# A change to a kernel

A Trainium2 kernel in raw Bass. Each change is traced through the code before it is run; then its result is given, and at the end why.

## The inputs

From the reference program:

~~~python
kernel_name = 'mk_conv_seq_d1_conv_nchw64_fd24cd'
_drawn_inputs = setup_inputs
def setup_inputs(seed: int = 0):
    np.random.seed(seed)
    _w = jnp.asarray
    def _rec_inputs():
        import jax
        import jax.numpy as jnp
        _gk = jax.random.key(seed)
        x = -7.109e-05 + 0.9999 * jax.random.normal(jax.random.fold_in(_gk, 1), (16, 64, 256, 256), jnp.float32)
        return x
    x = _rec_inputs()
    def _L0_conv_setup():
        import jax, jax.numpy as jnp
        import numpy as np
        C = 64
        RED = 16
        def _dwconv(x, w, b, pad):
            y = jax.lax.conv_general_dilated(x, w, window_strides=(1, 1), padding=[(pad, pad), (pad, pad)], dimension_numbers=('NCHW', 'OIHW', 'NCHW'), feature_group_count=x.shape[1])
            return y + b[None, :, None, None]
        key = jax.random.key(seed)
        ks = jax.random.split(key, 12)
        N, H, W = (16, 256, 256)
        s = 0.05
        return {'x': jax.random.normal(ks[0], (N, C, H, W), jnp.float32), 'w7': jax.random.normal(ks[1], (C, 1, 7, 7), jnp.float32) * s, 'b7': jax.random.normal(ks[2], (C,), jnp.float32) * s, 'w5': jax.random.normal(ks[3], (C, 1, 5, 5), jnp.float32) * s, 'b5': jax.random.normal(ks[4], (C,), jnp.float32) * s, 'w3': jax.random.normal(ks[5], (C, 1, 3, 3), jnp.float32) * s, 'b3': jax.random.normal(ks[6], (C,), jnp.float32) * s, 'fc1_w': jax.random.normal(ks[7], (C // RED, C), jnp.float32) * s, 'fc1_b': jax.random.normal(ks[8], (C // RED,), jnp.float32) * s, 'fc2_w': jax.random.normal(ks[9], (C, C // RED), jnp.float32) * s, 'fc2_b': jax.random.normal(ks[10], (C,), jnp.float32) * s, 'w1x1': jax.random.normal(ks[11], (C, C, 1, 1), jnp.float32) * s, 'b1x1': jnp.zeros((C,), jnp.float32)}
    _L0_conv_all = _L0_conv_setup()
    _L0_conv_in = {k: v for k, v in _L0_conv_all.items() if k in ('w7', 'b7', 'w5', 'b5', 'w3', 'b3', 'fc1_w', 'fc1_b', 'fc2_w', 'fc2_b', 'w1x1', 'b1x1', )}
    del _L0_conv_all
    return {
        "x": x,
        "L0_conv_w7": _L0_conv_in["w7"],
        "L0_conv_b7": _L0_conv_in["b7"],
        "L0_conv_w5": _L0_conv_in["w5"],
        "L0_conv_b5": _L0_conv_in["b5"],
        "L0_conv_w3": _L0_conv_in["w3"],
        "L0_conv_b3": _L0_conv_in["b3"],
        "L0_conv_fc1_w": _L0_conv_in["fc1_w"],
        "L0_conv_fc1_b": _L0_conv_in["fc1_b"],
        "L0_conv_fc2_w": _L0_conv_in["fc2_w"],
        "L0_conv_fc2_b": _L0_conv_in["fc2_b"],
        "L0_conv_w1x1": _L0_conv_in["w1x1"],
        "L0_conv_b1x1": _L0_conv_in["b1x1"],
    }
def setup_inputs(seed=0):
    import zlib
    import numpy as np
    out = dict(_drawn_inputs(seed))
    spreads = {'L0_conv_b1x1': (0.0, 0.1)}
    factors = {'L0_conv_b7': 5.465,
     'L0_conv_b5': 6.034,
     'L0_conv_b3': 5.224,
     'L0_conv_fc1_b': 64.0,
     'L0_conv_fc2_b': 8.0,
     'L0_conv_fc1_w': 8.0,
     'L0_conv_fc2_w': 8.0}
    for name, (base, spread) in spreads.items():
        noise = np.random.default_rng([zlib.crc32(name.encode()), seed]).standard_normal(out[name].shape)
        drawn = base * np.exp(spread * noise) if base else spread * noise
        out[name] = jnp.asarray(drawn.astype(out[name].dtype))
    for name, factor in factors.items():
        out[name] = (out[name] * factor).astype(out[name].dtype)
    return out
~~~

## The kernel

This version passes the check below.

~~~python
import concourse.bass as bass
from concourse import mybir
from contextlib import ExitStack
def conv_se_kernel(nc, x, w7, b7, w5, b5, w3, b3, fc1_w, fc1_b, fc2_w, fc2_b, w1x1, b1x1, out):
    f32 = mybir.dt.float32
    f32r = mybir.dt.float32r
    ALU = mybir.AluOpType
    ACT = mybir.ActivationFunctionType
    ds = bass.ds
    N, C, H, W = x.shape
    R = fc1_w.shape[0]
    KS = w7.shape[-1]
    PAD = KS // 2
    B32 = 32
    WO = B32 - (KS - 1)
    J = -(-W // WO)
    JT = W - (J - 1) * WO
    XW = (J - 1) * WO + B32
    GQ = 4
    KH = 2
    KK = H // GQ // KH
    K = KH * KK
    NC = 4
    DK = 3
    BANDS = DK * GQ
    HW2 = H * W // KH
    BLK = C // NC
    KKC = KK // BLK
    TILE = KKC * W
    CH = GQ * TILE
    P = 128
    STEPS = N * BLK
    zscr = nc.dram_tensor("z_scratch", (N, C, KH, GQ, KK, W), f32).ap()
    bscr = nc.dram_tensor("band_scratch", (C, B32, KS, WO), f32).ap()
    x_rows = x.rearrange("n c (h k g) w -> n g k (c h) w", h=KH, k=KK, g=GQ)
    z_rows = zscr.rearrange("n c h g k w -> n (g k) (c h) w")
    z_chan = zscr.rearrange("n c h g k w -> n (c h) g (k w)")
    b_chan = bscr.rearrange("c p a m -> p c (a m)")
    x_chan = x.rearrange("n c (h r) w -> n (c h) (r w)", h=KH)
    out_chan = out.rearrange("n c (h r) w -> n (c h) (r w)", h=KH)
    ctx = ExitStack()
    with ctx:
        def sb(name, shape, dt=f32):
            return ctx.enter_context(nc.sbuf_tensor(name, shape, dt))
        def pb(name, shape):
            return ctx.enter_context(nc.psum_tensor(name, shape, f32))
        def sem(name):
            return ctx.enter_context(nc.semaphore(name))
        xin = sb("xin", [P, 2, NC, KH, XW])
        xT = sb("xT", [P, 2, 2, J, K])
        hi = sb("hi", [P, 2, 2, 2, J, K + 2], f32r)
        lo = sb("lo", [P, 2, 2, 2, J, K + 2], f32r)
        wraw = sb("wraw", [B32, 2, NC, KS, WO])
        whi = sb("whi", [P, 2, NC, BANDS, B32], f32r)
        wlo = sb("wlo", [P, 2, NC, BANDS, B32], f32r)
        zt = sb("zt", [P, 2, KH, J, B32])
        zrow = sb("zrow", [P, 2, NC, KH, W])
        sum_a = sb("sum_a", [P, 2 * C])
        sum_b = sb("sum_b", [P, 2 * C])
        mixbuf = sb("mixbuf", [P, 3, 2, CH])
        zin, xres, oout = mixbuf[:, 0], mixbuf[:, 1], mixbuf[:, 2]
        zhi = sb("zhi", [P, CH], f32r)
        zlo = sb("zlo", [P, CH], f32r)
        bands = bass.AP(mixbuf, 0, [[3 * 2 * CH, P], [C * WO, 2], [WO, C], [1, WO]])
        w2 = sb("w2", [P, P])
        w2hi = sb("w2hi", [P, P], f32r)
        w2lo = sb("w2lo", [P, P], f32r)
        obias = sb("obias", [P, 1])
        cur = sb("cur", [P, C])
        mean = sb("mean", [C, 1])
        hid = sb("hid", [R, 1])
        gate = sb("gate", [P, 1])
        ident = sb("ident", [C, C])
        dup = sb("dup", [C, C, KH])
        taps = sb("taps", [KS * KS, 9, B32])
        even = sb("even", [P, C])
        half0 = sb("half0", [P, 1])
        half1 = sb("half1", [P, 1])
        ones = sb("ones", [P, 1])
        k7 = sb("k7", [C, KS, KS])
        k5 = sb("k5", [C, 5, 5])
        k3 = sb("k3", [C, 3, 3])
        bdw = sb("bdw", [C, 3])
        vecs = sb("vecs", [C, 3])
        vecd = sb("vecd", [P, 3])
        kT = sb("kT", [KS * KS, C])
        fc1s = sb("fc1s", [R, C])
        fc1b = sb("fc1b", [R, 1])
        fc1T = sb("fc1T", [C, P])
        fc2s = sb("fc2s", [C, R])
        fc2T = sb("fc2T", [R, P])
        w1s = sb("w1s", [C, C])
        w1d = sb("w1d", [C, C, KH])
        wbase = sb("wbase", [P, C, KH])
        ps_conv = pb("ps_conv", [P, 2, KH, 512])
        ps_mix = pb("ps_mix", [P, 2, 512])
        ps_se = pb("ps_se", [P, 512])
        params_loaded = sem("params_loaded")
        consts_made = sem("consts_made")
        pads_zeroed = sem("pads_zeroed")
        kern_summed = sem("kern_summed")
        bias_summed = sem("bias_summed")
        small_mm = sem("small_mm")
        small_copied = sem("small_copied")
        band_mm = sem("band_mm")
        band_copied_act = sem("band_copied_act")
        band_copied_dve = sem("band_copied_dve")
        band_stored = sem("band_stored")
        x_loaded = [sem("x_loaded0"), sem("x_loaded1")]
        w_loaded = [sem("w_loaded0"), sem("w_loaded1")]
        xT_done = sem("xT_done")
        hi_done = sem("hi_done")
        lo_done = sem("lo_done")
        whi_done = sem("whi_done")
        wlo_done = sem("wlo_done")
        wlo_copied = sem("wlo_copied")
        conv_done = sem("conv_done")
        zt_done = sem("zt_done")
        zrow_done = sem("zrow_done")
        z_stored = [sem("z_stored0"), sem("z_stored1")]
        z_loaded = [sem("z_loaded0"), sem("z_loaded1")]
        res_loaded = [sem("res_loaded0"), sem("res_loaded1")]
        zhi_done = sem("zhi_done")
        zlo_done = sem("zlo_done")
        mix_done = sem("mix_done")
        out_done = sem("out_done")
        out_stored = [sem("out_stored0"), sem("out_stored1")]
        cur_done = sem("cur_done")
        se_sum = sem("se_sum")
        mean_done = sem("mean_done")
        se_fc1 = sem("se_fc1")
        hid_done = sem("hid_done")
        se_fc2 = sem("se_fc2")
        gate_done = sem("gate_done")
        w2_done = sem("w2_done")
        w2hi_done = sem("w2hi_done")
        w2lo_done = sem("w2lo_done")
        se_bias = sem("se_bias")
        obias_done = sem("obias_done")
        def need(eng, s, v):
            if not isinstance(v, int) or v > 0:
                eng.wait_ge(s, v)
        def run(engine, step):
            def block(b, conv, first=False, last=False):
                step(b * BLK, 0, b - 1, conv, True, 0, 2)
                if first:
                    step(b * BLK + 1, 1, b - 1, conv, True, 1, 2)
                    step(b * BLK + 2, 2, b - 1, conv, True, 2, 2)
                with engine.Fori(1 if first else 0, BLK // 2 - (2 if last else 1)) as pair:
                    for s in (1, 2):
                        q = 2 * pair + s
                        step(b * BLK + q, q, b - 1, conv, True, s, 2)
                if last:
                    step(b * BLK + BLK - 3, BLK - 3, b - 1, conv, True, 1, 2)
                    step(b * BLK + BLK - 2, BLK - 2, b - 1, conv, True, 2, 1)
                step(b * BLK + BLK - 1, BLK - 1, b - 1, conv, True, BLK - 1, 0 if last else 2)
            step(0, 0, -1, True, False, 0, 2)
            step(1, 1, -1, True, False, 1, 2)
            with engine.Fori(1, BLK // 2) as pair:
                step(2 * pair, 2 * pair, -1, True, False, 2, 2)
                step(2 * pair + 1, 2 * pair + 1, -1, True, False, 1, 2)
            block(1, True, first=True)
            with engine.Fori(2, N - 1) as b:
                block(b, True)
            block(N - 1, True, last=True)
            block(N, False)
        def blocks(w, g, par):
            return w[B32 * g:B32 * g + B32, par, :, GQ - g:GQ - g + KS, 0:WO]
        def piece(q):
            cols = PIECES[q][2] - PIECES[q][1]
            return ps_conv[:, q % 4 // 2, q % 2, 0:cols * C].rearrange("p (m c) -> p c m", c=C)
        PIECES = [(e, m, min(m + 8, WO)) for e in range(2) for m in range(0, WO, 8)]
        block_ = ctx.enter_context(nc.Block())
        @block_.sync
        def _(sp):
            col = lambda v: v.rearrange("(c a) -> c a", a=1)
            for dst, src in ((k7[:, :, :], w7[:, 0]), (k5[:, :, :], w5[:, 0]), (k3[:, :, :], w3[:, 0]),
                             (bdw[:, 0:1], col(b7)), (bdw[:, 1:2], col(b5)), (bdw[:, 2:3], col(b3)),
                             (vecs[:, 1:2], col(b1x1)), (vecs[:, 2:3], col(fc2_b)),
                             (fc1s[:, :], fc1_w), (fc1b[:, :], col(fc1_b)), (fc2s[:, :], fc2_w),
                             (w1s[:, :], w1x1[:, :, 0, 0])):
                sp.dma_start(dst, src).then_inc(params_loaded, 16)
            def load_x(n, q, par):
                for g in (0, 2, 1, 3):
                    sp.dma_start(xin[B32 * g:B32 * g + B32, par, :, :, PAD:PAD + W].rearrange("p c h w -> p (c h) w"),
                                 x_rows[n, g, :, ds(q * NC * KH, NC * KH), :]
                                 ).then_inc(x_loaded[par], 16)
            def load_w(q, par):
                sp.dma_start(wraw[:, par].rearrange("p c a m -> p c (a m)"),
                             b_chan[:, ds(q * NC, NC), :]).then_inc(w_loaded[par], 16)
            load_x(0, 0, 0)
            load_x(0, 1, 1)
            b_taps = bscr.rearrange("c p a m -> a p c m")
            for dy in range(KS):
                e, r = dy // GQ, dy % GQ
                if r == 0:
                    sp.wait_ge(band_copied_act, 2 * e + 2)
                    sp.wait_ge(band_copied_dve, 2 * e + 2)
                sp.dma_start(b_taps[dy], bands[B32 * r:B32 * r + B32, e]).then_inc(band_stored, 16)
            sp.wait_ge(band_stored, KS * 16)
            load_w(0, 0)
            load_w(1, 1)
            def load_z(n, tau, s, par):
                need(sp, zhi_done, 2 * tau - 2)
                need(sp, zlo_done, 2 * tau - 2)
                sp.dma_start(zin[:, par].rearrange("p (g a) -> p g a", g=GQ),
                             z_chan[n, :, :, ds(s * TILE, TILE)]).then_inc(z_loaded[par], 16)
            def load_res(n, tau, s, par):
                need(sp, out_done, 4 * tau - 4)
                sp.dma_start(xres[:, par], x_chan[n, :, ds(s * CH, CH)]).then_inc(res_loaded[par], 16)
            def step(t, q, n, conv, mix, s, left):
                par = s % 2
                if conv and left == 2:
                    n2, q2, done = (t + 2) // BLK, (t + 2) % BLK, t + 1
                    if not isinstance(t, int):
                        n2, q2, done = sp.snap(n2), sp.snap(q2), sp.snap(done)
                    sp.wait_ge(xT_done, 4 * t + 4)
                    load_x(n2, q2, par)
                    sp.wait_ge(wlo_done, done)
                    load_w(q2, par)
                if mix:
                    tau = t - BLK
                    if s == 0:
                        sp.wait_ge(z_stored[0], 16 * (t // 2))
                        sp.wait_ge(z_stored[1], 16 * (t // 2))
                        load_z(n, tau, 0, 0)
                        load_res(n, tau, 0, 0)
                    if s < BLK - 1:
                        load_z(n, tau + 1, q + 1, 1 - par)
                        load_res(n, tau + 1, q + 1, 1 - par)
                if conv:
                    sp.wait_ge(zrow_done, 8 * t + 8)
                    sp.dma_start(z_rows[n + 1, :, ds(q * NC * KH, NC * KH), :],
                                 zrow[:, par].rearrange("p c h w -> p (c h) w")).then_inc(z_stored[par], 16)
                if mix:
                    sp.wait_ge(out_done, 4 * tau + 4)
                    sp.dma_start(out_chan[n, :, ds(q * CH, CH)], oout[:, par]).then_inc(out_stored[par], 16)
            run(sp, step)
            sp.wait_ge(out_stored[0], 16 * N * BLK // 2)
            sp.wait_ge(out_stored[1], 16 * N * BLK // 2)
        @block_.gpsimd
        def _(pool):
            def zero(ap):
                nc.gpsimd.memset(ap, 0.0).then_inc(consts_made, 1)
            zero(ident[:, :])
            zero(dup[:, :, :])
            zero(taps[:, :, :])
            zero(even[:, :])
            zero(fc1T[:, :])
            nc.gpsimd.memset(ones[:, :], 1.0).then_inc(consts_made, 1)
            pool.wait_ge(consts_made, 6)
            for ap, pattern, cm in ((ident[:, :], [[-1, C]], 1), (dup[:, :, :], [[-1, C], [0, KH]], 1),
                                    (taps[:, 1:1 + KS, 0:KS], [[-KS, KS], [-1, KS]], 1),
                                    (even[:, :], [[-2, C]], 1)):
                nc.gpsimd.affine_select(out=ap, in_=ap, compare_op=ALU.not_equal, fill=1.0, base=0,
                                        pattern=pattern, channel_multiplier=cm).then_inc(consts_made, 1)
            def lo_half(t, par, h):
                pool.wait_ge(hi_done, 2 * t + h + 1)
                nc.gpsimd.tensor_tensor(
                    lo[:, par, h, :, :, 1:K + 1].rearrange("p n j k -> p (n j) k"),
                    xT[:, h].rearrange("p n j k -> p (n j) k"),
                    hi[:, par, h, :, :, 1:K + 1].bitcast(f32).rearrange("p n j k -> p (n j) k"),
                    ALU.subtract).then_inc(lo_done, 1)
            def w_lo(t, par):
                pool.wait_ge(whi_done, 4 * t + 4)
                nc.gpsimd.tensor_tensor(blocks(wlo, 0, par), wraw[:, par], blocks(whi, 0, par).bitcast(f32),
                                        ALU.subtract).then_inc(wlo_done, 1)
            def z_lo(tau, par):
                for h in range(2):
                    pool.wait_ge(zhi_done, 2 * tau + h + 1)
                    a, b = h * CH // 2, (h + 1) * CH // 2
                    nc.gpsimd.tensor_tensor(zlo[:, a:b], zin[:, par, a:b], zhi[:, a:b].bitcast(f32),
                                            ALU.subtract).then_inc(zlo_done, 1)
            def step(t, q, n, conv, mix, s, left):
                par = s % 2
                if mix and s:
                    z_lo(t - BLK, par)
                if conv and left:
                    w_lo(t + 1, 1 - par)
                    lo_half(t + 1, 1 - par, 0)
                    lo_half(t + 1, 1 - par, 1)
                if mix and not s:
                    z_lo(t - BLK, par)
            pool.wait_ge(pads_zeroed, 7)
            w_lo(0, 0)
            lo_half(0, 0, 0)
            lo_half(0, 0, 1)
            run(pool, step)
        @block_.scalar
        def _(act):
            act.wait_ge(consts_made, 10)
            nc.scalar.activation(gate[:, :], ones[:, :], ACT.Sigmoid).then_inc(gate_done, 1)
            for q, (e, m0, m1) in enumerate(PIECES):
                if q % 2:
                    act.wait_ge(band_mm, q + 1)
                    nc.scalar.activation(bands[:, e, :, m0:m1], piece(q), ACT.Copy).then_inc(band_copied_act, 1)
            def hi_half(t, par, h):
                act.wait_ge(xT_done, 4 * t + 2 * h + 2)
                need(act, conv_done, 4 * t + 2 * h - 6)
                nc.scalar.activation(hi[:, par, h, :, :, 1:K + 1].rearrange("p n j k -> p (n j) k"),
                                     xT[:, h].rearrange("p n j k -> p (n j) k"), ACT.Copy).then_inc(hi_done, 1)
            def w_hi(t, par):
                need(act, conv_done, 4 * t - 4)
                act.wait_ge(w_loaded[par], 16 * (t // 2) + 16)
                for g in range(GQ):
                    nc.scalar.activation(blocks(whi, g, par), wraw[:, par], ACT.Copy).then_inc(whi_done, 1)
            def pack(t, par, i):
                act.wait_ge(zt_done, 4 * t + i + 1)
                if i == 0:
                    need(act, z_stored[par], 16 * (t // 2))
                JW = (J - 1) * WO
                nc.scalar.activation(
                    zrow[:, par, i, :, 0:JW].rearrange("p h (j m) -> p h j m", m=WO),
                    zt[:, i % 2, :, 0:J - 1, 0:WO], ACT.Copy,
                    accum_out=sum_a[:, ds(t % (2 * BLK) * NC + i, 1)]).then_inc(zrow_done, 1)
                nc.scalar.activation(
                    zrow[:, par, i, :, JW:W], zt[:, i % 2, :, J - 1, 0:JT], ACT.Copy,
                    accum_out=sum_b[:, ds(t % (2 * BLK) * NC + i, 1)]).then_inc(zrow_done, 1)
            def z_hi(tau, par):
                act.wait_ge(z_loaded[par], 16 * (tau // 2) + 16)
                for h in range(2):
                    need(act, mix_done, 4 * tau - 2 + 2 * h)
                    a, b = h * CH // 2, (h + 1) * CH // 2
                    nc.scalar.activation(zhi[:, a:b], zin[:, par, a:b], ACT.Copy).then_inc(zhi_done, 1)
            def step(t, q, n, conv, mix, s, left):
                par = s % 2
                if mix and s:
                    z_hi(t - BLK, par)
                if conv:
                    if left:
                        w_hi(t + 1, 1 - par)
                    pack(t, par, 0)
                    if left:
                        hi_half(t + 1, 1 - par, 0)
                    pack(t, par, 1)
                    if left:
                        hi_half(t + 1, 1 - par, 1)
                    pack(t, par, 2)
                if mix and not s:
                    act.wait_ge(se_fc2, n + 1)
                    nc.scalar.activation(gate[:, :], ps_se[:, 2:3], ACT.Sigmoid,
                                         bias=vecd[:, 2:3]).then_inc(gate_done, 1)
                    act.wait_ge(w2_done, n + 1)
                    need(act, mix_done, 4 * (t - BLK))
                    nc.scalar.activation(w2hi[:, :], w2[:, :], ACT.Copy).then_inc(w2hi_done, 1)
                if conv:
                    pack(t, par, 3)
                if mix and not s:
                    z_hi(t - BLK, par)
            act.wait_ge(pads_zeroed, 7)
            w_hi(0, 0)
            hi_half(0, 0, 0)
            hi_half(0, 0, 1)
            run(act, step)
        @block_.vector
        def _(dve):
            for ap in (xin[:, :, :, :, 0:PAD].rearrange("p b n h w -> p (b n h) w"),
                       xin[:, :, :, :, PAD + W:XW].rearrange("p b n h w -> p (b n h) w"),
                       *(b[:, :, :, :, :, 0:K + 2:K + 1].bitcast(f32).rearrange("p a b n j k -> p (a b n j) k")
                         for b in (hi, lo)),
                       *(b[:, :, :, :, :].bitcast(f32).rearrange("p a c b m -> p (a c b m)") for b in (whi, wlo)),
                       w2[:, :]):
                nc.vector.memset(ap, 0.0).then_inc(pads_zeroed, 1)
            dve.wait_ge(params_loaded, 12 * 16)
            dve.wait_ge(pads_zeroed, 7)
            nc.vector.tensor_tensor(k7[:, 1:6, 1:6], k7[:, 1:6, 1:6], k5[:, :, :], ALU.add).then_inc(kern_summed, 1)
            dve.wait_ge(kern_summed, 1)
            nc.vector.tensor_tensor(k7[:, 2:5, 2:5], k7[:, 2:5, 2:5], k3[:, :, :], ALU.add).then_inc(kern_summed, 1)
            nc.vector.tensor_tensor(vecs[:, 0:1], bdw[:, 0:1], bdw[:, 1:2], ALU.add).then_inc(bias_summed, 1)
            dve.wait_ge(bias_summed, 1)
            nc.vector.tensor_tensor(vecs[:, 0:1], vecs[:, 0:1], bdw[:, 2:3], ALU.add).then_inc(bias_summed, 1)
            dve.wait_ge(consts_made, 10)
            for h in range(KH):
                nc.vector.tensor_copy(w1d[:, :, h], w1s[:, :]).then_inc(bias_summed, 1)
            nc.vector.reduce_sum(half0[:, :], even[:, :], axis=mybir.AxisListType.X).then_inc(bias_summed, 1)
            dve.wait_ge(bias_summed, 5)
            nc.vector.tensor_scalar(half1[:, :], half0[:, :], -1.0, 1.0, ALU.mult, ALU.add).then_inc(bias_summed, 1)
            dve.wait_ge(bias_summed, 6)
            dve.wait_ge(small_mm, 5)
            nc.vector.tensor_copy(kT[:, :], ps_se[0:KS * KS, 0:C]).then_inc(small_copied, 1)
            nc.vector.tensor_copy(fc1T[:, 0:R], ps_se[0:C, 64:64 + R]).then_inc(small_copied, 1)
            nc.vector.tensor_copy(fc2T[:, :], ps_se[0:R, 128:256]).then_inc(small_copied, 1)
            nc.vector.tensor_copy(vecd[:, :], ps_se[:, 256:259]).then_inc(small_copied, 1)
            for h, halfh in enumerate((half0, half1)):
                nc.vector.tensor_scalar(wbase[:, :, h],
                                        ps_mix[:, 0, 0:P].rearrange("p (c h) -> p c h", h=KH)[:, :, h],
                                        halfh[:, 0:1], None, ALU.mult).then_inc(small_copied, 1)
            for q, (e, m0, m1) in enumerate(PIECES):
                if q % 2 == 0:
                    dve.wait_ge(band_mm, q + 1)
                    nc.vector.tensor_copy(bands[:, e, :, m0:m1], piece(q)).then_inc(band_copied_dve, 1)
            def patches(t, par, h):
                if h == 0:
                    dve.wait_ge(x_loaded[par], 64 * (t // 2) + 64)
                need(dve, hi_done, 2 * t + h - 1)
                need(dve, lo_done, 2 * t + h - 1)
                for kh in range(KH):
                    src = bass.AP(xin, (par * NC + 2 * h) * KH * XW + kh * XW,
                                  [[2 * NC * KH * XW, P], [KH * XW, 2], [WO, J], [1, B32]])
                    nc.vector.transpose(xT[:, h, :, :, kh * KK:kh * KK + KK], src).then_inc(xT_done, 1)
            def w_lo_copy(t, par):
                dve.wait_ge(wlo_done, t + 1)
                for g in range(1, GQ):
                    nc.vector.tensor_copy(blocks(wlo, g, par), blocks(wlo, 0, par).bitcast(f32)
                                          ).then_inc(wlo_copied, 1)
            def rows(t, i):
                dve.wait_ge(conv_done, 4 * t + i + 1)
                need(dve, zrow_done, 2 * (4 * t + i - 1))
                nc.vector.transpose(zt[:, i % 2].rearrange("p h j m -> p h (j m)"),
                                    ps_conv[:, i % 2, :, 0:J * KK]).then_inc(zt_done, 1)
            def add(tau, par, i):
                if i == 0:
                    dve.wait_ge(res_loaded[par], 16 * (tau // 2) + 16)
                    need(dve, out_stored[par], 16 * (tau // 2))
                dve.wait_ge(mix_done, 4 * tau + i + 1)
                pick = lambda buf: buf[:, par].rearrange("p (k g w) -> p g k w", g=GQ, w=W)[:, GQ - 1 - i]
                nc.vector.scalar_tensor_tensor(
                    out=pick(oout), in0=ps_mix[:, i % 2, :].rearrange("p (k w) -> p k w", w=W),
                    scalar=obias[:, 0:1], in1=pick(xres), op0=ALU.add, op1=ALU.add).then_inc(out_done, 1)
            def step(t, q, n, conv, mix, s, left):
                par = s % 2
                head = mix and s == 0
                tau = t - BLK
                if head:
                    dve.wait_ge(zrow_done, 8 * t)
                    need(dve, se_sum, n)
                    nc.vector.tensor_tensor(cur[:, :], sum_a[:, ds(n % 2 * C, C)], sum_b[:, ds(n % 2 * C, C)],
                                            ALU.add).then_inc(cur_done, 1)
                if conv:
                    if left:
                        patches(t + 1, 1 - par, 0)
                    rows(t, 0)
                if head:
                    dve.wait_ge(se_sum, n + 1)
                    nc.vector.tensor_scalar(mean[:, :], ps_se[0:C, 0:1], 1.0 / (H * W), vecs[:, 0:1],
                                            ALU.mult, ALU.add).then_inc(mean_done, 1)
                if conv:
                    rows(t, 1)
                    if mix and not head:
                        add(tau, par, 0)
                if head:
                    dve.wait_ge(se_fc1, n + 1)
                    nc.vector.tensor_scalar(hid[:, :], ps_se[0:R, 1:2], fc1b[:, 0:1], 0.0,
                                            ALU.add, ALU.max).then_inc(hid_done, 1)
                if conv:
                    if left:
                        patches(t + 1, 1 - par, 1)
                    if left:
                        w_lo_copy(t + 1, 1 - par)
                    rows(t, 2)
                    if mix and not head:
                        add(tau, par, 1)
                if head:
                    dve.wait_ge(gate_done, n + 2)
                    need(dve, se_bias, n)
                    nc.vector.tensor_scalar(w2[:, :], wbase[:, :, :].rearrange("p c h -> p (c h)"), gate[:, 0:1],
                                            None, ALU.mult).then_inc(w2_done, 1)
                    dve.wait_ge(w2_done, n + 1)
                    dve.wait_ge(w2hi_done, n + 1)
                    nc.vector.tensor_tensor(w2lo[:, :], w2[:, :], w2hi[:, :].bitcast(f32),
                                            ALU.subtract).then_inc(w2lo_done, 1)
                if conv:
                    rows(t, 3)
                if head:
                    dve.wait_ge(se_bias, n + 1)
                    nc.vector.tensor_scalar(obias[:, :], ps_se[:, 3:4], vecd[:, 1:2], None,
                                            ALU.add).then_inc(obias_done, 1)
                    dve.wait_ge(obias_done, n + 1)
                if mix:
                    for i in range(2 if conv and not head else 0, 4):
                        add(tau, par, i)
            patches(0, 0, 0)
            patches(0, 0, 1)
            w_lo_copy(0, 0)
            run(dve, step)
        @block_.tensor
        def _(pe):
            mm = nc.tensor.matmul
            pe.wait_ge(kern_summed, 2)
            pe.wait_ge(bias_summed, 6)
            dupm = dup[:, :, :].rearrange("p c h -> p (c h)")
            for o, a, b in ((ps_se[0:KS * KS, 0:C], k7[:, :, :].rearrange("p a b -> p (a b)"), ident[:, :]),
                            (ps_se[0:C, 64:64 + R], fc1s[:, :], ident[0:R, 0:R]),
                            (ps_se[0:R, 128:256], fc2s[:, :], dupm),
                            (ps_se[:, 256:259], dupm, vecs[:, :]),
                            (ps_mix[:, 0, 0:P], w1d[:, :, :].rearrange("p c h -> p (c h)"), dupm)):
                mm(o, a, b, start=True, stop=True).then_inc(small_mm, 1)
            pe.wait_ge(small_copied, 6)
            flat = taps[:, :, :].rearrange("k a q -> k (a q)")
            for q, (e, m0, m1) in enumerate(PIECES):
                if q >= 4:
                    pe.wait_ge(band_copied_act if q % 2 else band_copied_dve, (q - 4) // 2 + 1)
                for m in range(m0, m1):
                    at = (GQ * e + 1) * B32 - m
                    last = mm(ps_conv[:, q % 4 // 2, q % 2, (m - m0) * C:(m - m0 + 1) * C],
                              flat[:, at:at + P], kT[:, :], start=True, stop=True)
                last.then_inc(band_mm, 1)
            def conv_chan(t, par, i):
                h, n = i // 2, i % 2
                if i == 0:
                    pe.wait_ge(wlo_copied, 3 * t + 3)
                if n == 0:
                    pe.wait_ge(lo_done, 2 * t + h + 1)
                need(pe, zt_done, 4 * t + i - 1)
                terms = [(w, src, dk) for dk in (1, 0, 2) for w, src in ((whi, hi), (whi, lo), (wlo, hi))]
                for m, (w, src, dk) in enumerate(terms):
                    for kh in range(KH):
                        last = mm(ps_conv[:, i % 2, kh, 0:J * KK], w[:, par, i, GQ * dk:GQ * dk + GQ].rearrange("p g m -> p (g m)"),
                                  src[:, par, h, n, :, kh * KK + dk:kh * KK + dk + KK],
                                  start=(m == 0), stop=(m == len(terms) - 1))
                last.then_inc(conv_done, 1)
            def mix_tile(tau, par, i):
                if i % 2 == 0:
                    pe.wait_ge(zlo_done, 2 * tau + i // 2 + 1)
                need(pe, out_done, 4 * tau + i - 1)
                a = i * TILE
                for m, (w, src) in enumerate(((w2hi, zhi), (w2hi, zlo), (w2lo, zhi))):
                    last = mm(ps_mix[:, i % 2, :], w[:, :], src[:, a:a + TILE], start=(m == 0), stop=(m == 2))
                last.then_inc(mix_done, 1)
            def step(t, q, n, conv, mix, s, left):
                par = s % 2
                tau = t - BLK
                if not (mix and s == 0):
                    order = ("c0", "c1", "m0", "c2", "m1", "c3", "m2", "m3")
                    for what in order:
                        i = int(what[1])
                        if what[0] == "c" and conv:
                            conv_chan(t, par, i)
                        if what[0] == "m" and mix:
                            mix_tile(tau, par, i)
                    return
                if conv:
                    conv_chan(t, par, 0)
                pe.wait_ge(cur_done, n + 1)
                mm(ps_se[0:C, 0:1], cur[:, :], ones[:, :], start=True, stop=True).then_inc(se_sum, 1)
                if conv:
                    conv_chan(t, par, 1)
                pe.wait_ge(mean_done, n + 1)
                mm(ps_se[:, 1:2], fc1T[:, :], mean[:, :], start=True, stop=True).then_inc(se_fc1, 1)
                if conv:
                    conv_chan(t, par, 2)
                pe.wait_ge(hid_done, n + 1)
                mm(ps_se[:, 2:3], fc2T[:, :], hid[:, :], start=True, stop=True).then_inc(se_fc2, 1)
                if conv:
                    conv_chan(t, par, 3)
                pe.wait_ge(w2_done, n + 1)
                mm(ps_se[:, 3:4], w2[:, :], vecd[:, 0:1], start=True, stop=True).then_inc(se_bias, 1)
                pe.wait_ge(w2lo_done, n + 1)
                for i in range(4):
                    mix_tile(tau, par, i)
            run(pe, step)
_INS = ["x", "L0_conv_w7", "L0_conv_b7", "L0_conv_w5", "L0_conv_b5", "L0_conv_w3", "L0_conv_b3", "L0_conv_fc1_w",
        "L0_conv_fc1_b", "L0_conv_fc2_w", "L0_conv_fc2_b", "L0_conv_w1x1", "L0_conv_b1x1"]
def kernel(**inputs):
    import numpy as _np
    import concourse.bacc as _bacc
    from concourse import mybir as _mybir
    from concourse.bass_utils import run_bass_kernel_spmd as _run
    nc = _bacc.Bacc("TRN2", target_bir_lowering=False, num_devices=1)
    arrays, args = {}, []
    for name in _INS:
        a = _np.ascontiguousarray(inputs[name])
        arrays[f"in_{name}_dram"] = a
        args.append(nc.dram_tensor(f"in_{name}_dram", a.shape, _mybir.dt.from_np(a.dtype), kind="ExternalInput").ap())
    shape = inputs["x"].shape
    args.append(nc.dram_tensor("out_0_dram", shape, _mybir.dt.float32, kind="ExternalOutput").ap())
    conv_se_kernel(nc, *args)
    r = _run(nc, [arrays], core_ids=[0])
    return r.results[0]["out_0_dram"]
~~~

## The check

Each version is built for the chip and then run in the instruction-level simulator with its race detector on. The run must end, and the outputs must be finite and agree with the reference within bounds. A version can fail by a data race, a semaphore race, a deadlock, NaN or inf, wrong values, a read of memory that it has not written, or a refusal by the build. The simulator fills memory that was never written with NaN and refuses most reads of bytes that still belong to an earlier tile. The race detector takes semaphore waits and drains, with what follows from them, as order. Queue order serves between TensorE's matmuls and transposes, except in the row-tile case below; on another engine it does not order a compute instruction's write after an earlier compute instruction's read, whatever the distance. It also counts as data races, when nothing orders them, two engines on one PSUM bank and 32-partition quadrant, reads included; two matmuls from different row tiles of one tiling mode into one bank and quadrant; and two Pool instructions in which different Q7 cores both read or both write the same 16 partitions, the cores being counted from each operand's start partition. A wait on an engine's compute instruction covers its earlier compute instructions. Most reads of SBUF or PSUM bytes last written under another tensor's name are refused, padding included.

## Change 1, to the kernel above

~~~diff
--- before.py
+++ after.py
@@ -31,11 +31,9 @@
     P = 128
     STEPS = N * BLK
     zscr = nc.dram_tensor("z_scratch", (N, C, KH, GQ, KK, W), f32).ap()
-    bscr = nc.dram_tensor("band_scratch", (C, B32, KS, WO), f32).ap()
     x_rows = x.rearrange("n c (h k g) w -> n g k (c h) w", h=KH, k=KK, g=GQ)
     z_rows = zscr.rearrange("n c h g k w -> n (g k) (c h) w")
     z_chan = zscr.rearrange("n c h g k w -> n (c h) g (k w)")
-    b_chan = bscr.rearrange("c p a m -> p c (a m)")
     x_chan = x.rearrange("n c (h r) w -> n (c h) (r w)", h=KH)
     out_chan = out.rearrange("n c (h r) w -> n (c h) (r w)", h=KH)
     ctx = ExitStack()
@@ -50,7 +48,7 @@
         xT = sb("xT", [P, 2, 2, J, K])
         hi = sb("hi", [P, 2, 2, 2, J, K + 2], f32r)
         lo = sb("lo", [P, 2, 2, 2, J, K + 2], f32r)
-        wraw = sb("wraw", [B32, 2, NC, KS, WO])
+        bands = sb("bands", [P, BLK, KS, WO])
         whi = sb("whi", [P, 2, NC, BANDS, B32], f32r)
         wlo = sb("wlo", [P, 2, NC, BANDS, B32], f32r)
         zt = sb("zt", [P, 2, KH, J, B32])
@@ -61,7 +59,6 @@
         zin, xres, oout = mixbuf[:, 0], mixbuf[:, 1], mixbuf[:, 2]
         zhi = sb("zhi", [P, CH], f32r)
         zlo = sb("zlo", [P, CH], f32r)
-        bands = bass.AP(mixbuf, 0, [[3 * 2 * CH, P], [C * WO, 2], [WO, C], [1, WO]])
         w2 = sb("w2", [P, P])
         w2hi = sb("w2hi", [P, P], f32r)
         w2lo = sb("w2lo", [P, P], f32r)
@@ -105,9 +102,7 @@
         band_mm = sem("band_mm")
         band_copied_act = sem("band_copied_act")
         band_copied_dve = sem("band_copied_dve")
-        band_stored = sem("band_stored")
         x_loaded = [sem("x_loaded0"), sem("x_loaded1")]
-        w_loaded = [sem("w_loaded0"), sem("w_loaded1")]
         xT_done = sem("xT_done")
         hi_done = sem("hi_done")
         lo_done = sem("lo_done")
@@ -140,6 +135,8 @@
         def need(eng, s, v):
             if not isinstance(v, int) or v > 0:
                 eng.wait_ge(s, v)
+        def following(q):
+            return (q + 1) % BLK if isinstance(q, int) else q + 1
         def run(engine, step):
             def block(b, conv, first=False, last=False):
                 step(b * BLK, 0, b - 1, conv, True, 0, 2)
@@ -156,20 +153,29 @@
                 step(b * BLK + BLK - 1, BLK - 1, b - 1, conv, True, BLK - 1, 0 if last else 2)
             step(0, 0, -1, True, False, 0, 2)
             step(1, 1, -1, True, False, 1, 2)
-            with engine.Fori(1, BLK // 2) as pair:
+            with engine.Fori(1, BLK // 2 - 1) as pair:
                 step(2 * pair, 2 * pair, -1, True, False, 2, 2)
                 step(2 * pair + 1, 2 * pair + 1, -1, True, False, 1, 2)
+            step(BLK - 2, BLK - 2, -1, True, False, 2, 2)
+            step(BLK - 1, BLK - 1, -1, True, False, 1, 2)
             block(1, True, first=True)
             with engine.Fori(2, N - 1) as b:
                 block(b, True)
             block(N - 1, True, last=True)
             block(N, False)
-        def blocks(w, g, par):
-            return w[B32 * g:B32 * g + B32, par, :, GQ - g:GQ - g + KS, 0:WO]
-        def piece(q):
-            cols = PIECES[q][2] - PIECES[q][1]
-            return ps_conv[:, q % 4 // 2, q % 2, 0:cols * C].rearrange("p (m c) -> p c m", c=C)
+        def blocks(w, g, par, i):
+            return w[B32 * g:B32 * g + B32, par, i, GQ - g:GQ - g + KS, 0:WO]
+        def bands_of(i, q):
+            return bands[B32 * i:B32 * i + B32, ds(q, 1)].rearrange("p q a m -> p (q a) m")
+        def copy_piece(copy, q, sem_):
+            e, m0, m1 = PIECES[q]
+            src = ps_conv[:, q % 4 // 2, q % 2, 0:(m1 - m0) * C].rearrange("p (m q i) -> p i q m", i=NC, q=BLK)
+            for r in range(min(GQ, KS - GQ * e)):
+                for i in range(NC):
+                    copy(bands[B32 * i:B32 * i + B32, :, GQ * e + r, m0:m1],
+                         src[B32 * r:B32 * r + B32, i]).then_inc(sem_, 1)
         PIECES = [(e, m, min(m + 8, WO)) for e in range(2) for m in range(0, WO, 8)]
+        COPIED = [sum(NC * min(GQ, KS - GQ * p[0]) for p in PIECES[q % 2:q + 1:2]) for q in range(len(PIECES))]
         block_ = ctx.enter_context(nc.Block())
         @block_.sync
         def _(sp):
@@ -185,21 +191,8 @@
                     sp.dma_start(xin[B32 * g:B32 * g + B32, par, :, :, PAD:PAD + W].rearrange("p c h w -> p (c h) w"),
                                  x_rows[n, g, :, ds(q * NC * KH, NC * KH), :]
                                  ).then_inc(x_loaded[par], 16)
-            def load_w(q, par):
-                sp.dma_start(wraw[:, par].rearrange("p c a m -> p c (a m)"),
-                             b_chan[:, ds(q * NC, NC), :]).then_inc(w_loaded[par], 16)
             load_x(0, 0, 0)
             load_x(0, 1, 1)
-            b_taps = bscr.rearrange("c p a m -> a p c m")
-            for dy in range(KS):
-                e, r = dy // GQ, dy % GQ
-                if r == 0:
-                    sp.wait_ge(band_copied_act, 2 * e + 2)
-                    sp.wait_ge(band_copied_dve, 2 * e + 2)
-                sp.dma_start(b_taps[dy], bands[B32 * r:B32 * r + B32, e]).then_inc(band_stored, 16)
-            sp.wait_ge(band_stored, KS * 16)
-            load_w(0, 0)
-            load_w(1, 1)
             def load_z(n, tau, s, par):
                 need(sp, zhi_done, 2 * tau - 2)
                 need(sp, zlo_done, 2 * tau - 2)
@@ -211,13 +204,11 @@
             def step(t, q, n, conv, mix, s, left):
                 par = s % 2
                 if conv and left == 2:
-                    n2, q2, done = (t + 2) // BLK, (t + 2) % BLK, t + 1
+                    n2, q2 = (t + 2) // BLK, (t + 2) % BLK
                     if not isinstance(t, int):
-                        n2, q2, done = sp.snap(n2), sp.snap(q2), sp.snap(done)
+                        n2, q2 = sp.snap(n2), sp.snap(q2)
                     sp.wait_ge(xT_done, 4 * t + 4)
                     load_x(n2, q2, par)
-                    sp.wait_ge(wlo_done, done)
-                    load_w(q2, par)
                 if mix:
                     tau = t - BLK
                     if s == 0:
@@ -261,10 +252,6 @@
                     xT[:, h].rearrange("p n j k -> p (n j) k"),
                     hi[:, par, h, :, :, 1:K + 1].bitcast(f32).rearrange("p n j k -> p (n j) k"),
                     ALU.subtract).then_inc(lo_done, 1)
-            def w_lo(t, par):
-                pool.wait_ge(whi_done, 4 * t + 4)
-                nc.gpsimd.tensor_tensor(blocks(wlo, 0, par), wraw[:, par], blocks(whi, 0, par).bitcast(f32),
-                                        ALU.subtract).then_inc(wlo_done, 1)
             def z_lo(tau, par):
                 for h in range(2):
                     pool.wait_ge(zhi_done, 2 * tau + h + 1)
@@ -276,13 +263,11 @@
                 if mix and s:
                     z_lo(t - BLK, par)
                 if conv and left:
-                    w_lo(t + 1, 1 - par)
                     lo_half(t + 1, 1 - par, 0)
                     lo_half(t + 1, 1 - par, 1)
                 if mix and not s:
                     z_lo(t - BLK, par)
             pool.wait_ge(pads_zeroed, 7)
-            w_lo(0, 0)
             lo_half(0, 0, 0)
             lo_half(0, 0, 1)
             run(pool, step)
@@ -290,20 +275,19 @@
         def _(act):
             act.wait_ge(consts_made, 10)
             nc.scalar.activation(gate[:, :], ones[:, :], ACT.Sigmoid).then_inc(gate_done, 1)
-            for q, (e, m0, m1) in enumerate(PIECES):
-                if q % 2:
-                    act.wait_ge(band_mm, q + 1)
-                    nc.scalar.activation(bands[:, e, :, m0:m1], piece(q), ACT.Copy).then_inc(band_copied_act, 1)
+            for q in range(1, len(PIECES), 2):
+                act.wait_ge(band_mm, q + 1)
+                copy_piece(lambda o, a: nc.scalar.activation(o, a, ACT.Copy), q, band_copied_act)
             def hi_half(t, par, h):
                 act.wait_ge(xT_done, 4 * t + 2 * h + 2)
                 need(act, conv_done, 4 * t + 2 * h - 6)
                 nc.scalar.activation(hi[:, par, h, :, :, 1:K + 1].rearrange("p n j k -> p (n j) k"),
                                      xT[:, h].rearrange("p n j k -> p (n j) k"), ACT.Copy).then_inc(hi_done, 1)
-            def w_hi(t, par):
+            def w_hi(t, q, par):
                 need(act, conv_done, 4 * t - 4)
-                act.wait_ge(w_loaded[par], 16 * (t // 2) + 16)
-                for g in range(GQ):
-                    nc.scalar.activation(blocks(whi, g, par), wraw[:, par], ACT.Copy).then_inc(whi_done, 1)
+                for i in range(NC):
+                    for g in range(GQ):
+                        nc.scalar.activation(blocks(whi, g, par, i), bands_of(i, q), ACT.Copy).then_inc(whi_done, 1)
             def pack(t, par, i):
                 act.wait_ge(zt_done, 4 * t + i + 1)
                 if i == 0:
@@ -328,7 +312,7 @@
                     z_hi(t - BLK, par)
                 if conv:
                     if left:
-                        w_hi(t + 1, 1 - par)
+                        w_hi(t + 1, following(q), 1 - par)
                     pack(t, par, 0)
                     if left:
                         hi_half(t + 1, 1 - par, 0)
@@ -348,7 +332,9 @@
                 if mix and not s:
                     z_hi(t - BLK, par)
             act.wait_ge(pads_zeroed, 7)
-            w_hi(0, 0)
+            act.wait_ge(band_copied_act, COPIED[-1])
+            act.wait_ge(band_copied_dve, COPIED[-2])
+            w_hi(0, 0, 0)
             hi_half(0, 0, 0)
             hi_half(0, 0, 1)
             run(act, step)
@@ -385,10 +371,9 @@
                 nc.vector.tensor_scalar(wbase[:, :, h],
                                         ps_mix[:, 0, 0:P].rearrange("p (c h) -> p c h", h=KH)[:, :, h],
                                         halfh[:, 0:1], None, ALU.mult).then_inc(small_copied, 1)
-            for q, (e, m0, m1) in enumerate(PIECES):
-                if q % 2 == 0:
-                    dve.wait_ge(band_mm, q + 1)
-                    nc.vector.tensor_copy(bands[:, e, :, m0:m1], piece(q)).then_inc(band_copied_dve, 1)
+            for q in range(0, len(PIECES), 2):
+                dve.wait_ge(band_mm, q + 1)
+                copy_piece(nc.vector.tensor_copy, q, band_copied_dve)
             def patches(t, par, h):
                 if h == 0:
                     dve.wait_ge(x_loaded[par], 64 * (t // 2) + 64)
@@ -398,11 +383,17 @@
                     src = bass.AP(xin, (par * NC + 2 * h) * KH * XW + kh * XW,
                                   [[2 * NC * KH * XW, P], [KH * XW, 2], [WO, J], [1, B32]])
                     nc.vector.transpose(xT[:, h, :, :, kh * KK:kh * KK + KK], src).then_inc(xT_done, 1)
-            def w_lo_copy(t, par):
-                dve.wait_ge(wlo_done, t + 1)
-                for g in range(1, GQ):
-                    nc.vector.tensor_copy(blocks(wlo, g, par), blocks(wlo, 0, par).bitcast(f32)
-                                          ).then_inc(wlo_copied, 1)
+            def w_lo(t, q, par):
+                dve.wait_ge(whi_done, 16 * t + 16)
+                for i in range(NC):
+                    nc.vector.tensor_tensor(blocks(wlo, i, par, i), bands_of(i, q),
+                                            blocks(whi, i, par, i).bitcast(f32), ALU.subtract).then_inc(wlo_done, 1)
+                dve.wait_ge(wlo_done, 4 * t + 4)
+                for i in range(NC):
+                    for g in range(GQ):
+                        if g != i:
+                            nc.vector.tensor_copy(blocks(wlo, g, par, i), blocks(wlo, i, par, i).bitcast(f32)
+                                                  ).then_inc(wlo_copied, 1)
             def rows(t, i):
                 dve.wait_ge(conv_done, 4 * t + i + 1)
                 need(dve, zrow_done, 2 * (4 * t + i - 1))
@@ -446,7 +437,7 @@
                     if left:
                         patches(t + 1, 1 - par, 1)
                     if left:
-                        w_lo_copy(t + 1, 1 - par)
+                        w_lo(t + 1, following(q), 1 - par)
                     rows(t, 2)
                     if mix and not head:
                         add(tau, par, 1)
@@ -471,7 +462,7 @@
                         add(tau, par, i)
             patches(0, 0, 0)
             patches(0, 0, 1)
-            w_lo_copy(0, 0)
+            w_lo(0, 0, 0)
             run(dve, step)
         @block_.tensor
         def _(pe):
@@ -489,7 +480,7 @@
             flat = taps[:, :, :].rearrange("k a q -> k (a q)")
             for q, (e, m0, m1) in enumerate(PIECES):
                 if q >= 4:
-                    pe.wait_ge(band_copied_act if q % 2 else band_copied_dve, (q - 4) // 2 + 1)
+                    pe.wait_ge(band_copied_act if q % 2 else band_copied_dve, COPIED[q - 4])
                 for m in range(m0, m1):
                     at = (GQ * e + 1) * B32 - m
                     last = mm(ps_conv[:, q % 4 // 2, q % 2, (m - m0) * C:(m - m0 + 1) * C],
@@ -498,7 +489,7 @@
             def conv_chan(t, par, i):
                 h, n = i // 2, i % 2
                 if i == 0:
-                    pe.wait_ge(wlo_copied, 3 * t + 3)
+                    pe.wait_ge(wlo_copied, 12 * t + 12)
                 if n == 0:
                     pe.wait_ge(lo_done, 2 * t + h + 1)
                 need(pe, zt_done, 4 * t + i - 1)
~~~

### Trace

1. The hunks in order.
 - DRAM `bscr`, `b_chan` removed.
 - SBUF `wraw` removed; `bands` becomes its own tensor `[P, BLK, KS, WO]`; the alias on `mixbuf` goes.
 - Semaphores `band_stored`, `w_loaded` removed.
 - `following(q)` added; the first-block loop loses its last trip, replaced by steps 14 and 15.
 - `blocks` takes `i`; `bands_of`, `copy_piece`, `COPIED` added.
 - SP: band stores and `load_w` removed, with the `wlo_done` wait.
 - Pool: `w_lo` removed.
 - ACT: pieces copied through `copy_piece`; `w_hi` does 16 activations; two band waits before `w_hi(0, 0, 0)`.
 - DVE: `copy_piece`; `w_lo` does 4 subtractions and 12 copies.
 - PE: thresholds become `COPIED[q - 4]` and `12 * t + 12`.

2. Constants: WO=26, J=10, XW=266, KK=32, K=64, NC=4, BLK=16, CH=2048, STEPS=256. SBUF growth: `bands` is 16·7·26·4 = 11648 B, `wraw` was 2·4·7·26·4 = 5824 B, net +5824. Large tensors now: 17024 + 10240 + 42240 + 24576 + 5120 + 16384 + 49152 + 16384 + 11648 = 192768. Sums, w2 tensors and the small constants add about 8 to 9 KB, so about 201 KB against about 212,800 B usable. Over 5 KiB remains; space closes.

3. Do the pieces land at the right channel? PIECES has 8 entries: widths 8, 8, 8, 2 for e=0 and again for e=1. The matmul puts column m at `(m - m0) * C` with channel c inside. `"p (m q i) -> p i q m"` splits c = 4q+i. `src[B32 * r:B32 * r + B32, i]` is [32, 16, m]; the destination `bands[B32 * i:..., :, GQ * e + r, m0:m1]` is [32, 16, m]. Tap row dy = 4e+r, as the removed `e, r = dy // GQ, dy % GQ` had it. For e=1, r runs 0..2, dy 4..6. All q, i, dy and m 0..25 are written once. `bands_of(i, q)` then yields channel 4q+i, the one that `conv_chan` takes as `w[:, par, i]`. Values and initialisation close.

4. Legality of the copies. VectorE and ScalarE read fp32 PSUM and write fp32 SBUF; partitions move from 32r to 32i through dim 0 of one input. Starts are 0, 32, 64, 96 with 32 rows. The DVE form is a single-input copy. Closed.

5. COPIED by hand: q=0,1 → 16; q=2,3 → 32; q=4,5 → 44; q=6,7 → 56. PE before piece 4 (bank of piece 0) waits `band_copied_dve` ≥ 16: piece 0 is finished. Piece 5 waits ACT ≥ 16; piece 6 waits DVE ≥ 32; piece 7 ACT ≥ 32. Each bank has one reader engine, since even pieces use even banks. `COPIED[-1]` = 56 for ACT and `COPIED[-2]` = 56 for DVE, exactly the totals. No PSUM overlap.

6. Could the first convolution overwrite banks still being copied? PE waits `wlo_copied` ≥ 12; DVE increments it after `whi_done` ≥ 16; ACT produced those after both waits of 56. The chain covers every copy. The same chain orders the DVE reads of `bands` after ACT's writes, and ACT's own reads wait on its own semaphore, which the Trainium skill asks for on a read after a write (measured there for VectorE). Closed.

7. Operands of the subtraction: `bands_of(i, q)` starts at 32i and `blocks(whi, i, par, i)` at 32i. The Trainium skill's page on VectorE warns of two SBUF inputs in different quadrants; here they match for every i, which is why block i rather than block 0 is the seed. The output at 32i is f32r. Shapes are [32, 7, 26] throughout: `ds(q, 1)` gives [32, 1, 7, 26], and strides 182 and 26 merge. Closed.

8. Counts per step: `whi_done` gains 16, waited `16 * t + 16`; `wlo_done` gains 4, waited `4 * t + 4`; `wlo_copied` gains 12, waited `12 * t + 12`. At t=0: 16, 4, 12. At t=100: 1616, 404, 1212. At t=255: 4096, 1024, 3072, below the 8192 that `x_loaded` already reaches. Each has one incrementing engine. The 12 copies read seed block i after the `wlo_done` wait and write only g ≠ i, so no copy writes what another reads.

9. Reuse of `whi[par]` and `wlo[par]`. Is the weight of t-2 still in use? ACT waits `conv_done` 4t-4, which is all four channels of t-2. PE had waited `wlo_copied` 12(t-2)+12 before those, so the DVE reads of `whi` at t-2 are done as well. DVE writes `wlo` for t only after `whi_done` 16t+16, which stands after that ACT wait. For t=1 `need` sees 0 and skips, but par 1 has never been used; its zeroing is covered by `pads_zeroed` on ACT and on DVE. Closed.

10. What did the removed waits also protect? `load_x` keeps `xT_done` 4t+4, the true release of `xin`. On Pool, `lo_half` waits `hi_done`, and ACT's `hi_half` waits `conv_done` 4t+2h-6, the last reader of `lo[par, h]`; the old `whi_done` wait is not needed there. `mixbuf` no longer holds bands, so its first writers have nothing earlier to order against. Nothing else reads `wlo_done` except DVE. Closed.

11. Does `following` stay in 0..15? First block: steps 0, 1 → 1, 2; the loop runs pair 1..6, q 2..13 → 3..14; peeled 14 → 15 and 15 → `16 % 16` = 0. Ordinary blocks: pair 0..6, q 1..14 → 2..15, then integer 15 → 0. Last block: pair 0..5, q to 12 → 13, then 13 → 14, 14 → 15, and q=15 has `left` 0. The next load in SP at peeled t=14, 15 gives integers n2=1, q2=0, 1. Parities: s=2 → 0 and s=1 → 1. Without the peel, q+1 would reach 16; the peel closes this.

12. Deadlock at the start: DVE `patches(0,·)` needs x only, then `w_lo(0)` waits for ACT's 16. ACT needs the 56s, which DVE issued before `patches`. No cycle. In steady state, DVE in step t waits for `w_hi(t+1)`, which ACT issues before `pack(t, 0)` and which needs `conv_done` 4t, i.e. step t-1. PE finished those after `rows(t-1, ·)`, earlier in DVE's queue. With mix, `z_hi` precedes it and needs z loads and mix results of tau-1, whose `add`s are also earlier in DVE's queue. At a head, `w_hi` is ahead of the gate waits. Closed.

13. Register demand: ACT and DVE gain addresses offset by a loop expression. Both already use `ds` of such expressions for `sum_a`. How many registers the lowering takes for the 16 activations and 4 subtractions per step is not decidable from the printed lines; a small risk of refusal stays.

14. Weighing: no fault found. The riskiest new access is DVE's `w_lo` reading `bands` with a loop offset after ACT and DVE both wrote it; `act.wait_ge(band_copied_dve, COPIED[-2])` together with `whi_done` closes it, and the peeled steps close its range. The forecast is a pass, the remaining doubt being the builder's handling of dynamic offsets.

Verdict before the run: it passes the check (chance of passing: 85 in 100).

### Result

The version passed the check.

## Why change 1 passed

A near version failed with a data race:

~~~text
RaceCondition: Serialization hazard (Pool instruction with Q7 core 0 reading SBUF partitions 32-47 then Pool instruction with Q7 core 2 reading SBUF partitions 32-47): the earlier instruction is Pool instruction #17 and engine Pool is only synchronized with Pool instructions through #15 when the current instruction issues; two Q7 cores both reading, or both writing, the same 16 SBUF partitions at the same time can corrupt data and hang the Pool engine (seen on trn2 hardware). Make the Pool engine wait for the earlier instruction's completion before it issues the current one.
Earlier instruction:
[cut]
~~~

From that version to this one:

~~~diff
--- before.py
+++ after.py
@@ -253,9 +253,4 @@
                     hi[:, par, h, :, :, 1:K + 1].bitcast(f32).rearrange("p n j k -> p (n j) k"),
                     ALU.subtract).then_inc(lo_done, 1)
-            def w_lo(t, q, par):
-                pool.wait_ge(whi_done, 16 * t + 16)
-                for i in range(NC):
-                    nc.gpsimd.tensor_tensor(blocks(wlo, i, par, i), bands_of(i, q),
-                                            blocks(whi, i, par, i).bitcast(f32), ALU.subtract).then_inc(wlo_done, 1)
             def z_lo(tau, par):
                 for h in range(2):
@@ -269,5 +264,4 @@
                     z_lo(t - BLK, par)
                 if conv and left:
-                    w_lo(t + 1, following(q), 1 - par)
                     lo_half(t + 1, 1 - par, 0)
                     lo_half(t + 1, 1 - par, 1)
@@ -275,5 +269,4 @@
                     z_lo(t - BLK, par)
             pool.wait_ge(pads_zeroed, 7)
-            w_lo(0, 0, 0)
             lo_half(0, 0, 0)
             lo_half(0, 0, 1)
@@ -391,7 +384,11 @@
                                   [[2 * NC * KH * XW, P], [KH * XW, 2], [WO, J], [1, B32]])
                     nc.vector.transpose(xT[:, h, :, :, kh * KK:kh * KK + KK], src).then_inc(xT_done, 1)
-            def w_lo_copy(t, par):
+            def w_lo(t, q, par):
+                dve.wait_ge(whi_done, 16 * t + 16)
                 for i in range(NC):
-                    dve.wait_ge(wlo_done, 4 * t + i + 1)
+                    nc.vector.tensor_tensor(blocks(wlo, i, par, i), bands_of(i, q),
+                                            blocks(whi, i, par, i).bitcast(f32), ALU.subtract).then_inc(wlo_done, 1)
+                dve.wait_ge(wlo_done, 4 * t + 4)
+                for i in range(NC):
                     for g in range(GQ):
                         if g != i:
@@ -441,5 +438,5 @@
                         patches(t + 1, 1 - par, 1)
                     if left:
-                        w_lo_copy(t + 1, 1 - par)
+                        w_lo(t + 1, following(q), 1 - par)
                     rows(t, 2)
                     if mix and not head:
@@ -466,5 +463,5 @@
             patches(0, 0, 0)
             patches(0, 0, 1)
-            w_lo_copy(0, 0)
+            w_lo(0, 0, 0)
             run(dve, step)
         @block_.tensor
~~~

The easiest place to break was the new low-part subtraction, whose operands now start at 32i because `bands_of(i, q)` lies there.

The near version ran it on Pool, as `nc.gpsimd.tensor_tensor(blocks(wlo, i, par, i), bands_of(i, q), ...)`, just ahead of `lo_half`. The message's rule is that two Q7 cores may not both read the same 16 partitions without a wait for the earlier instruction. Cores are counted from the operand's start partition. For i=1 the operands start at 32, so core 0 reads 32-47. `lo_half` starts at 0 over 128 rows, so its core 2 reads 32-47. That is likely the named pair; the wait on `hi_done` does not cover the subtraction. Which trip #17 belongs to is not printed.

The passing version runs it on `nc.vector`. The Pool operations left in the main phase, `lo_half` and `z_lo`, start at 0 over 128 partitions, so their core maps agree. The kernel before the change was safe because `blocks(wlo, 0, par)` and `wraw` start at 0.

On VectorE both SBUF inputs start at 32i, the same quadrant. `dve.wait_ge(wlo_done, 4 * t + 4)` orders the copies after their seeds, and `dve.wait_ge(whi_done, 16 * t + 16)` orders ACT's writes.

On a chip. No chip run of this version is shown, and a pass in the simulator leaves that open.

The trace in hindsight. The forecast was right. Steps 7 and 8 carry it: matching quadrants, and the counts 16, 4 and 12. The peel in step 11 is right too.

Step 12 has two false phrases. "the 56s, which DVE issued": only `band_copied_dve` is DVE's; ACT increments `band_copied_act` itself. "PE finished those after `rows(t-1, ·)`": the last convolution of t-1 waits `zt_done` 4t-2, so only rows 0 and 1 precede it, and row 3 itself waits `conv_done` 4t. The absence of a cycle stands.

No step mentions the Q7 core map, although step 10 goes over the removed Pool waits. The pass settles step 13's register doubt and shows that the tensors fit, as step 2 concluded.

To carry over. When work on 32-partition blocks is given to an engine, check on Pool the Q7 core map against neighbouring instructions with another start partition and no wait between; on VectorE, check that two SBUF inputs start in one quadrant.
